# A change to a kernel

A Trainium2 kernel in raw Bass. Each change is traced through the code before it is run; then its result is given, and at the end why.

## The inputs

From the reference program:

~~~python
kernel_name = 'mk_gnn_preln_d4_gnn_r8_a684e5'
~~~

The reference program's inputs, by name, type and shape:

~~~text
x: float32 [12500, 32]
src: int32 [400000]
dst: int32 [400000]
edge_attr_16: float32 [400000, 16]
edge_weight: float32 [400000]
L0_gnn_W1f: float32 [80, 64]
L0_gnn_b1f: float32 [64]
L0_gnn_W2f: float32 [64, 32]
L0_gnn_b2f: float32 [32]
L0_gnn_W1b: float32 [80, 64]
L0_gnn_b1b: float32 [64]
L0_gnn_W2b: float32 [64, 32]
L0_gnn_b2b: float32 [32]
L0_gnn_W1n: float32 [64, 64]
L0_gnn_b1n: float32 [64]
L0_gnn_W2n: float32 [64, 32]
L0_gnn_b2n: float32 [32]
L2_gnn_eps: float32 [1]
L3_gnn_W1: float32 [32, 64]
L3_gnn_b1: float32 [64]
L3_gnn_W2: float32 [64, 32]
L3_gnn_b2: float32 [32]
~~~

## The kernel

This version passes the check below. Parts that the changes do not touch are left out, as marked.

~~~python
from contextlib import ExitStack
import numpy as np
import concourse.bass as bass
from concourse import mybir
F32 = mybir.dt.float32
BF16 = mybir.dt.bfloat16
FP8 = mybir.dt.float8e4
I32 = mybir.dt.int32
ALU = mybir.AluOpType
ACT = mybir.ActivationFunctionType
AX = mybir.AxisListType.X
P = 128
# ... lines 13 to 32 left out
def build(nc, a, out, n_nodes, n_edges):
# ... lines 34 to 40 left out
    SPANS = max(NC // SPAN_CHUNKS, 1)
    BLOCKS = -(-n_nodes // P)
    assert BLOCKS % 2 == 0 and BLOCKS * CHUNK <= BANK
# ... lines 44 to 47 left out
    RECORDS = BLOCKS * STRIDE
    assert CAPACITY <= 256 or n_nodes < 12500
    PIECES = max(d for d in range(1, 8) if BLOCKS % d == 0)
    PIECE = BLOCKS // PIECES
# ... lines 52 to 70 left out
    counts = [dram(f"counts{lo}", [hi - lo, P, BLOCKS, SPAN // 4]) for lo, hi in HALVES]
    local_table = dram("local_table", [BLOCKS, P, DEEP * SPANS * 2])
    row_edges = dram("row_edges", [P, 1])
    worst_rank = dram("worst_rank", [P, CHUNK])
    feats = [dram(f"feats{n}", [BLOCKS * P, D]) for n in range(4)]
# ... lines 76 to 81 left out
    with ctx:
        def sb(name, shape, dt=F32, c=ctx):
            return c.enter_context(nc.sbuf_tensor(name, shape, dt))
        def sem(name, c=ctx):
            return c.enter_context(nc.semaphore(name))
# ... lines 87 to 97 left out
        before = sb("before", [P, P])
# ... lines 99 to 124 left out
        emptied = sem("emptied")
        with ExitStack() as c:
# ... lines 127 to 130 left out
            z_ready, filled, made, v = (sem(n) for n in ("z_ready", "filled", "made", "const_v"))
            IOTAS = 3 + (SPANS > 1)
            with nc.Block() as block:
# ... lines 134 to 170 left out
                def _(sp):
# ... lines 172 to 175 left out
                    tails = [(pre_dst[n_nodes:n_nodes + P], P)] + [(t[n_nodes:BLOCKS * P], D) for t in feats] * (BLOCKS * P > n_nodes)
# ... lines 177 to 179 left out
                    sp.dma_start(records[0:RECORDS].rearrange("(p b r) c -> p b (r c)", p=P, b=BLOCKS),
                                 empty.ap().bitcast(F32).to_broadcast([P, BLOCKS, STRIDE // P * WORDS])).then_inc(emptied, DMA)
        with ExitStack() as c:
# ... lines 183 to 198 left out
            loaded, v, stored, back, spanned, based = (
                sem(n) for n in ("idx_loaded", "idx_v", "idx_stored", "idx_back", "idx_spanned", "idx_based"))
            HEAD = (SPANS - 1) * SPAN_CHUNKS
            with nc.Block() as block:
# ... lines 203 to 230 left out
                def _(dve):
# ... lines 232 to 236 left out
                    step(nc.vector.tensor_reduce(chunk_low[:, :], by_chunk, AX, ALU.min))
                    step(nc.vector.tensor_reduce(chunk_high[:, :], by_chunk, AX, ALU.max))
                    step(nc.vector.tensor_copy(src_f[:, :, :], src_i[:, :, :]))
                    step(nc.vector.tensor_copy(src_t[:, :, :], src_f[:, :, :].rearrange("g p t -> g t p")))
                    step(nc.vector.tensor_reduce(low[:, :], chunk_low[:, :], AX, ALU.min))
                    step(nc.vector.tensor_reduce(high[:, :], chunk_high[:, :], AX, ALU.max))
# ... lines 243 to 247 left out
                    for row, out_, op in ((low_row, span_low, ALU.min), (high_row, span_high, ALU.max)):
                        if HEAD:
                            step(nc.vector.tensor_reduce(out_[:, 0:SPANS - 1], row[:, 0:HEAD].rearrange("o (s c) -> o s c", s=SPANS - 1), AX, op))
                        step(nc.vector.tensor_reduce(out_[:, SPANS - 1:SPANS], row[:, HEAD:NC], AX, op))
# ... lines 252 to 258 left out
                    step(nc.vector.tensor_reduce(widest_span[:, :], span_high[:, :], AX, ALU.max))
# ... lines 260 to 271 left out
                    step(nc.vector.tensor_reduce(widest[:, :], extent[:, :], AX, ALU.max))
# ... lines 273 to 277 left out
        def layernorm(step, act_done, dve_ready, n, t):
            mean, var, xc, sq = t
            step(nc.vector.tensor_reduce(mean[:, :], x[:, :, :], AX, ALU.add))
# ... lines 281 to 283 left out
            step(nc.vector.tensor_reduce(var[:, :], sq[:, :, :], AX, ALU.add))
# ... lines 285 to 299 left out
        with ExitStack() as c:
# ... lines 301 to 308 left out
            w_in, v, ready, rooted, s_cols, s_tr, s_feat, s_mm, s_out, s_st = (sem(n) for n in names)
            with nc.Block() as block:
                @block.sync
                def _(sp):
# ... lines 313 to 315 left out
                    with sp.Fori(0, TURNS) as i:
                        sp.wait_ge(s_out, i * 2 + 2)
                        for n, table in enumerate((pre_src, pre_dst)):
                            sp.dma_start(table[0:n_nodes].rearrange("(p j) f -> p j f", p=LANES)[:, bass.ds(i * QUAD, QUAD)],
# ... lines 320 to 322 left out
                def _(dve):
                    step = Chain(dve, v)
                    layernorm(step, rooted, ready, 1, t)
                    with dve.Fori(0, TURNS) as i:
                        nc.vector.tensor_copy(cols[:, :, :], h[:, bass.ds(i * QUAD, QUAD), :]).then_inc(s_cols, 1)
# ... lines 328 to 352 left out
        def node_mlp(tag, given, k, w1, b1, w2, fn, taken):
            with ExitStack() as c:
# ... lines 355 to 364 left out
                w_in, s_cols, s_tr, s_feat, s_hid, s_act, s_mm, s_out, s_turn = (sem(f"{tag}_{n}") for n in names)
                with nc.Block() as block:
# ... lines 367 to 372 left out
                    def _(dve):
                        with dve.Fori(0, TURNS) as i:
                            nc.vector.tensor_copy(cols[:, :, :], given[:, bass.ds(i * QUAD, QUAD), :]).then_inc(s_cols, 1)
# ... lines 376 to 378 left out
                            nc.vector.tensor_copy(taken[:, bass.ds(i * QUAD, QUAD), :],
# ... lines 380 to 403 left out
        def window_rows(sp, table, base):
            return table[bass.ds(base, WINDOW)]
        def fetch_base(eng, g):
            at = base_row[0:1, g:g + 1] if isinstance(g, int) else base_row[0:1, bass.ds(g, 1)]
            return eng.value_load(at, min_val=0, max_val=n_nodes - 1)
        def at_group(table, g):
            return table[g] if isinstance(g, int) else table[bass.ds(g, 1)].rearrange("o p t -> (o p) t")
        def row_group(table, g, first=0, count=TILES):
            flat = table.rearrange("g t p -> g (t p)")
            one = flat[g:g + 1] if isinstance(g, int) else flat[bass.ds(g, 1)]
# ... lines 414 to 420 left out
        def merge_steps(dve, s, count, cols, row, same, earlier, twin, away, to_row, rest=6):
# ... lines 422 to 427 left out
            add(nc.vector.tensor_reduce(twin[:, :], earlier[:, :, :], AX, ALU.add), 3)
# ... lines 429 to 431 left out
        def general_sum(c, tag, table, total, width, weights):
# ... lines 433 to 443 left out
            p_merged = c.enter_context(nc.psum_tensor(f"{tag}_g_p", [P, BANK], F32))
            g_got, g_added = sem(f"{tag}_g_got"), sem(f"{tag}_g_added")
            g_in, g_step, g_merged, g_copied, g_free, g_turn = stage = [
                sem(f"{tag}_g_{n}", c) for n in ("in", "step", "merged", "copied", "free", "turn")]
            loads = 4 if weights is not None else 3
            steps = 8 if weights is not None else 7
            def sync(sp):
                with sp.Fori(0, NG) as g:
                    for m in range(CHUNKS):
                        part = slice(m * CHUNK, (m + 1) * CHUNK)
                        sp.wait_ge(g_free, g * CHUNKS + (m + 1))
                        sp.dma_start(src_i[:, :], at_group(a["src"], g)[:, part]).then_inc(g_in, DMA)
                        sp.dma_start(cols[:, :], at_group(dst_cols, g)[:, part]).then_inc(g_in, DMA)
                        sp.dma_start(flat(same_row[:, :, :]), row_group(dst_rows, g, m * CHUNK, CHUNK)).then_inc(g_in, DMA)
                        if weights is not None:
                            sp.dma_start(wgt[:, :], at_group(weights, g)[:, part]).then_inc(g_in, DMA)
            def gpsimd(pool):
                pool.sem_inc(g_free, 1)
                with pool.Fori(0, NG) as g:
                    for m in range(CHUNKS):
                        n = g * CHUNKS + m
                        pool.wait_ge(g_in, n * (loads * DMA) + loads * DMA)
                        pool.sem_inc(g_turn, 1)
                        for t in range(CHUNK):
                            nc.gpsimd.indirect_dma_start(
                                out=got[:, t, 0:D], out_offset=None, in_=table,
                                in_offset=bass.IndirectOffsetOnAxis(ap=src_i[:, t:t + 1], axis=0)).then_inc(g_got, DMA)
                        pool.wait_ge(g_copied, n + 1)
                        pool.sem_inc(g_turn, 1)
                        for t in range(CHUNK):
                            nc.gpsimd.indirect_dma_start(
                                out=total, out_offset=bass.IndirectOffsetOnAxis(ap=to_row[:, t:t + 1], axis=0),
                                in_=merged[:, t, :], in_offset=None, compute_op=ALU.add).then_inc(g_added, DMA)
                            pool.wait_ge(g_added, n * (CHUNK * DMA) + (t + 1) * DMA)
                            pool.sem_inc(g_turn, 1)
                        pool.sem_inc(g_free, 1)
            def vector(dve):
                with dve.Fori(0, NG) as g:
                    for m in range(CHUNKS):
                        n = g * CHUNKS + m
                        dve.wait_ge(g_in, n * (loads * DMA) + loads * DMA)
                        nc.vector.memset(got[:, :, D:D + 1], 1.0).then_inc(g_step, 1)
                        merge_steps(dve, g_step, n * steps + 1, cols[:, :], same_row, same, earlier, twin, away, to_row)
                        if weights is not None:
                            dve.wait_ge(g_got, n * (CHUNK * DMA) + CHUNK * DMA)
                            nc.vector.tensor_tensor(got[:, :, 0:D], got[:, :, 0:D],
                                                    wgt[:, :].unsqueeze(2).to_broadcast([P, CHUNK, D]), ALU.mult).then_inc(g_step, 1)
                        dve.wait_ge(g_merged, n + 1)
                        nc.vector.tensor_copy(merged[:, :, :], p_merged[:, 0:CHUNK * width].rearrange(
                            "p (t w) -> p t w", t=CHUNK)).then_inc(g_copied, 1)
            def tensor(pe):
                with pe.Fori(0, NC) as n:
                    pe.wait_ge(g_got, n * (CHUNK * DMA) + CHUNK * DMA)
                    pe.wait_ge(g_step, n * steps + steps)
                    for t in range(CHUNK):
                        last = nc.tensor.matmul(p_merged[:, t * width:(t + 1) * width], same[:, t, :],
                                                got[:, t, 0:width], start=True, stop=True)
                    last.then_inc(g_merged, 1)
            def scalar(act):
                act.sem_inc(g_turn, 1)
            return sync, gpsimd, vector, tensor, scalar, stage
        def weighted_sum(tag, table, total, weights):
            with ExitStack() as c:
                LOADS = 3
                src_i = [sb(f"{tag}_src{k}", [P, TILES], I32, c=c) for k in range(2)]
                local = [sb(f"{tag}_local{k}", [P, TILES], c=c) for k in range(2)]
                wgt = [sb(f"{tag}_wgt{k}", [P, TILES], c=c) for k in range(2)]
                got = [sb(f"{tag}_got{k}", [P, TILES, D], c=c) for k in range(2)]
                hot = [sb(f"{tag}_hot{k}", [P, TILES, WINDOW], c=c) for k in range(2)]
                old = [sb(f"{tag}_old{k}", [WINDOW, D], c=c) for k in range(2)]
                new = [sb(f"{tag}_new{k}", [WINDOW, D], c=c) for k in range(2)]
                p_sum = [c.enter_context(nc.psum_tensor(f"{tag}_p{k}", [WINDOW, BANK], F32)) for k in range(2)]
                s_got = [sem(f"{tag}_got{k}") for k in range(2)]
                s_in, s_hot, s_summed, s_used, s_old = ([sem(f"{tag}_{n}{k}", c) for k in range(2)]
                                                       for n in ("in", "hot", "summed", "used", "old"))
                s_stored, s_turn = sem(f"{tag}_stored", c), sem(f"{tag}_turn", c)
                BIN = DEEP * SPANS
                RING = 5 if SPANS % 5 == 0 else 2
                place = [sb(f"{tag}_place{k}", [P, DEEP, SPANS, 2], c=c) for k in range(2)]
                place_b = [sb(f"{tag}_place_b{k}", [P, DEEP, SPANS, 2], BF16, c=c) for k in range(2)]
# ... lines 524 to 532 stand in the diff
                g_sync, g_gpsimd, g_vector, g_tensor, g_scalar, g_stage = general_sum(c, tag, table, total, D, weights)
                half = BLOCKS // 2
                assert half <= PAIRS or n_nodes < 12500
                KEPT = len(HALVES) * DMA
                BOTH = min(half, PAIRS)
                with nc.Block() as block:
                    @block.sync
                    def _(sp):
                        def load(k, g, i):
                            sp.wait_ge(s_summed[k], i + 1)
                            sp.dma_start(src_i[k][:, :], at_group(a["src"], g)).then_inc(s_in[k], DMA)
                            sp.dma_start(local[k][:, :], at_group(local_cols, g)).then_inc(s_in[k], DMA)
                            sp.dma_start(wgt[k][:, :], at_group(weights, g)).then_inc(s_in[k], DMA)
                        def add_window(k, g, i):
                            base = fetch_base(sp, g)
                            rows = window_rows(sp, total, base)
                            sp.dma_start(old[k][:, :], rows).then_inc(s_old[k], DMA)
                            sp.wait_ge(s_used[k], i + 2)
                            sp.dma_start(rows, new[k][:, :]).then_inc(s_stored, DMA)
                            sp.wait_ge(s_stored, (g + 1) * DMA)
                            sp.sem_inc(s_turn, 1)
                        def load_block(k, b, turn):
                            sp.wait_ge(s_to, (turn + 1) * SPANS)
                            table = local_table[b] if isinstance(b, int) else local_table[bass.ds(b % BLOCKS, 1)].rearrange("o p n -> (o p) n")
                            sp.dma_start(place[k][:, :, :, :].rearrange("p d s w -> p (d s w)"), table).then_inc(s_place[k], DMA)
                        def fast():
                            load(0, 0, 0)
                            load_block(0, 0, 0)
                            with sp.Fori(0, BOTH) as i:
                                for k in range(2):
                                    load(1 - k, i * 2 + (k + 1), i + k)
                                    load_block(1 - k, i * 2 + (k + 1), i * 2 + (k + 1))
                                    add_window(k, i * 2 + k, i)
                            if BOTH < half:
                                with sp.Fori(BOTH, half) as i:
                                    for k in range(2):
                                        load_block(1 - k, i * 2 + (k + 1), i * 2 + (k + 1))
                            if BOTH < PAIRS:
                                with sp.Fori(BOTH, PAIRS) as i:
                                    for k in range(2):
                                        load(1 - k, i * 2 + (k + 1), i + k)
                                        add_window(k, i * 2 + k, i)
                            add_window(0, NG - 1, PAIRS)
                            sp.wait_ge(s_place[0], (half + 1) * DMA)
                            sp.wait_ge(s_most, 1)
                            sp.dma_start(row_edges, most[:, :]).then_inc(s_row_most, DMA)
                            sp.wait_ge(s_row_most, DMA)
                            sp.dma_start(row_most[:, :], row_edges.rearrange("p o -> o p")).then_inc(s_row_most, DMA)
                        both_paths(sp, all_fit, fast, lambda: g_sync(sp))
                    @block.gpsimd
                    def _(pool):
                        def gather(k, i):
                            pool.wait_ge(s_in[k], i * (LOADS * DMA) + LOADS * DMA)
                            pool.sem_inc(s_turn, 1)
                            for t in range(TILES):
                                nc.gpsimd.indirect_dma_start(
                                    out=got[k][:, t, :], out_offset=None, in_=table,
                                    in_offset=bass.IndirectOffsetOnAxis(ap=src_i[k][:, t:t + 1], axis=0)).then_inc(s_got[k], DMA)
                        def fast():
                            with pool.Fori(0, PAIRS) as i:
                                gather(0, i)
                                gather(1, i)
                            gather(0, PAIRS)
                        both_paths(pool, all_fit, fast, lambda: g_gpsimd(pool))
                    @block.vector
                    def _(dve):
                        def one_hot(k, i):
                            dve.wait_ge(s_in[k], i * (LOADS * DMA) + LOADS * DMA)
                            nc.vector.tensor_tensor(
                                hot[k][:, :, :], column[:, 0:WINDOW].unsqueeze(1).to_broadcast([P, TILES, WINDOW]),
                                local[k][:, :].unsqueeze(2).to_broadcast([P, TILES, WINDOW]), ALU.is_equal).then_inc(s_hot[k], 1)
                        def weigh(k, i):
                            dve.wait_ge(s_got[k], i * (TILES * DMA) + TILES * DMA)
                            nc.vector.tensor_tensor(got[k][:, :, :], got[k][:, :, :],
                                                    wgt[k][:, :].unsqueeze(2).to_broadcast([P, TILES, D]), ALU.mult).then_inc(s_hot[k], 1)
                        def add_old(k, i):
# ... lines 609 to 618 stand in the diff
                                place_b[k][:, :, :, 0:1].rearrange("p d s o -> p (d s) o").to_broadcast([P, BIN, P]), ALU.is_equal).then_inc(s_from, 1)
                            for s in range(SPANS):
                                dve.wait_ge(s_count, b * SPANS + (s + 1))
                                for d in range(DEEP):
                                    last = nc.vector.tensor_scalar(to_hot[(k * SPANS + s) % RING][:, d, :], column_b[:, :],
                                                                   place[k][:, d, s, 1:2], None, ALU.is_equal)
# ... lines 625 to 630 stand in the diff
                            with dve.Fori(0, BOTH) as i:
                                for k in range(2):
                                    weigh(k, i)
                                    one_hot(1 - k, i + k)
                                    one_hot_block(k, i * 2 + k, i)
                                    add_old(k, i)
                            if BOTH < half:
                                with dve.Fori(BOTH, half) as i:
                                    for k in range(2):
                                        one_hot_block(k, i * 2 + k, i)
                            if BOTH < PAIRS:
                                with dve.Fori(BOTH, PAIRS) as i:
                                    for k in range(2):
                                        weigh(k, i)
                                        one_hot(1 - k, i + k)
# ... lines 646 to 654 stand in the diff
                            step(nc.vector.tensor_copy(dense[:, :], held[:, :]))
                        def general():
                            nc.vector.tensor_copy(dense[:, :], all_fit[:, :])
                            g_vector(dve)
                        both_paths(dve, all_fit, fast, general)
                    @block.scalar
                    def _(act):
                        def copy_block(k, b, turn):
                            act.wait_ge(s_kept[k], turn * KEPT + KEPT)
                            for s in range(SPANS):
# ... lines 665 to 676 stand in the diff
                                for k in range(2):
                                    copy_block(k, i * 2 + k, i)
                            for k in range(2):
                                act.wait_ge(s_kept[k], (half + 1) * KEPT)
                        both_paths(act, all_fit, fast, lambda: g_scalar(act))
                    @block.tensor
                    def _(pe):
                        def sum_group(k, i):
                            pe.wait_ge(s_got[k], i * (TILES * DMA) + TILES * DMA)
                            pe.wait_ge(s_hot[k], i * 2 + 2)
                            pe.wait_ge(s_used[k], i + 1)
                            for t in range(TILES):
                                last = nc.tensor.matmul(p_sum[k][:, 0:D], hot[k][:, t, :], got[k][:, t, :],
                                                        start=t == 0, stop=t == TILES - 1)
                            last.then_inc(s_summed[k], 1)
                        def count_block(k, b):
                            pe.wait_ge(s_from, b * 2 + 2)
# ... lines 694 to 700 stand in the diff
                                last.then_inc(s_count, 1)
                        def fast():
                            pe.sem_inc(s_count, RING)
                            for k in range(2):
                                pe.sem_inc(s_summed[k], 1)
                            with pe.Fori(0, BOTH) as i:
                                for k in range(2):
                                    sum_group(k, i)
                                    count_block(k, i * 2 + k)
                            if BOTH < half:
                                with pe.Fori(BOTH, half) as i:
                                    for k in range(2):
                                        count_block(k, i * 2 + k)
                            if BOTH < PAIRS:
                                with pe.Fori(BOTH, PAIRS) as i:
                                    for k in range(2):
                                        sum_group(k, i)
# ... lines 718 to 724 stand in the diff
                parts = sb(f"{tag}_parts", [P, BLOCKS, SPLIT], BF16, c=c)
                piece = [sb(f"{tag}_piece{q}", [P, PIECE, SPAN], FP8, c=c) for q in range(PIECES)]
                wide = sb(f"{tag}_wide", [SPLIT, SPAN], c=c)
                QUARTERS = SPAN // P
                old = sb(f"{tag}_old", [P, QUARTERS, width], c=c)
                new = sb(f"{tag}_new", [P, QUARTERS, width], c=c)
                p_wide = c.enter_context(nc.psum_tensor(f"{tag}_p_wide", [SPLIT, SPAN], F32))
                p_node = c.enter_context(nc.psum_tensor(f"{tag}_p_node", [P, BANK], F32))
                s_piece = [sem(f"{tag}_piece{q}", c) for q in range(PIECES)]
                s_feat, s_parts, s_used, s_copied, s_node, s_old, s_new, s_stored, s_turn = stage = [
                    sem(f"{tag}_{n}", c) for n in ("feat", "parts", "used", "copied", "node", "old", "new", "stored", "turn")]
                g_sync, g_gpsimd, g_vector, g_tensor, g_scalar, g_stage = general_sum(c, tag, table[0:n_nodes], total, width, None)
                with nc.Block() as block:
                    @block.sync
                    def _(sp):
                        def fast():
                            sp.dma_start(feat[:, :, :], table.rearrange("(b p) f -> p b f", p=P)).then_inc(s_feat, DMA)
                            for span_table, (lo, hi) in zip(counts, HALVES):
                                with sp.Fori(lo, hi) as s:
                                    for q in range(PIECES):
                                        sp.wait_ge(s_used, s * PIECES + (q + 1))
                                        sp.dma_start(piece[q].ap().bitcast(F32), span_table[bass.ds(s - lo, 1), :, q * PIECE:(q + 1) * PIECE, :].rearrange(
                                            "o p b n -> (o p) b n")).then_inc(s_piece[q], DMA)
                        both_paths(sp, dense, fast, lambda: g_sync(sp))
                    @block.gpsimd
                    def _(pool):
                        both_paths(pool, dense, lambda: pool.sem_inc(s_turn, 1), lambda: g_gpsimd(pool))
                    @block.vector
                    def _(dve):
                        def fast():
                            step = Chain(dve, s_parts)
                            dve.wait_ge(s_feat, DMA)
                            for n in range(PARTS):
                                part = parts[:, :, n * D:(n + 1) * D]
                                step(nc.vector.tensor_copy(part, feat[:, :, :]))
                                if n < PARTS - 1:
                                    step(nc.vector.tensor_tensor(feat[:, :, :], feat[:, :, :], part, ALU.subtract))
                            step(nc.vector.memset(parts[:, :, PARTS * D:SPLIT], 1.0))
                            with dve.Fori(0, SPANS) as s:
                                dve.wait_ge(s_node, s + 1)
                                dve.wait_ge(s_old, s * DMA + DMA)
                                nc.vector.tensor_tensor(new[:, :, :], p_node[:, 0:QUARTERS * width].rearrange("p (q w) -> p q w", q=QUARTERS),
                                                        old[:, :, :], ALU.add).then_inc(s_new, 1)
                        both_paths(dve, dense, fast, lambda: g_vector(dve))
                    @block.scalar
                    def _(act):
                        def fast():
                            with act.Fori(0, SPANS) as s:
                                base = act.value_load(span_row[0:1, bass.ds(s, 1)], min_val=0, max_val=n_nodes - 1)
                                rows = total[bass.ds(base, SPAN)].rearrange("(q p) w -> p q w", p=P)
                                act.dma_start(old[:, :, :], rows).then_inc(s_old, DMA)
                                act.wait_ge(s_used, s * PIECES + 2 * PIECES)
                                nc.scalar.activation(wide[:, :], p_wide[:, :], ACT.Copy).then_inc(s_copied, 1)
                                act.wait_ge(s_new, s + 1)
                                act.dma_start(rows, new[:, :, :]).then_inc(s_stored, DMA)
                                act.wait_ge(s_stored, s * DMA + DMA)
                                act.sem_inc(s_turn, 1)
                        both_paths(act, dense, fast, lambda: g_scalar(act))
                    @block.tensor
                    def _(pe):
                        def fast():
                            pe.sem_inc(s_used, PIECES)
                            pe.wait_ge(s_parts, 2 * PARTS)
                            with pe.Fori(0, SPANS) as s:
                                for q in range(PIECES):
                                    pe.wait_ge(s_piece[q], s * DMA + DMA)
                                    pe.sem_inc(s_turn, 1)
                                    for b in range(PIECE):
                                        last = nc.tensor.matmul(p_wide[:, :], parts[:, q * PIECE + b, :], piece[q][:, b, :],
                                                                start=q == 0 and b == 0, stop=q == PIECES - 1 and b == PIECE - 1)
                                    last.then_inc(s_used, 1)
                                pe.wait_ge(s_copied, s + 1)
                                for q in range(QUARTERS):
                                    last = nc.tensor.matmul(p_node[:, q * width:(q + 1) * width], wide[:, q * P:(q + 1) * P],
                                                            gather_parts[:, 0:width], start=True, stop=True)
                                last.then_inc(s_node, 1)
                        both_paths(pe, dense, fast, lambda: g_tensor(pe))
                cleared([*s_piece, *stage, *g_stage])
        BANKS = [(0, 3), (3, CHUNK)]
        def flat(ap):
# ... lines 805 to 824 left out
        with ExitStack() as c:
# ... lines 826 to 836 left out
            own = [sb(f"e_own{k}", [P, CHUNK, BLOCKS], BF16, c=c) for k in range(2)]
            ranked = sb("e_ranked", [P, CHUNK, BLOCKS], c=c)
# ... lines 839 to 841 left out
            carry = sb("e_carry", [1, BLOCKS], BF16, c=c)
# ... lines 843 to 857 left out
            s_in, s_got, s_used, s_old = ([sem(f"e_{n}{k}", ctx if n == "got" else c) for k in range(2)]
                                           for n in ("in", "got", "used", "old"))
            s_recs = [sem(f"e_recs{q}") for q in range(2)]
            (s_w, s_const, s_hot_t, s_step, s_hidden, s_relu, s_flow, s_flowed, s_summed, s_ranked, s_carried, s_sent,
             s_stored, s_turn, s_worst, s_split) = (sem(f"e_{n}", c) for n in (
# ... lines 863 to 868 left out
            s_fits, s_turn_v, s_worst_in = (sem(f"e_{n}", c) for n in ("fits", "worst_step", "worst_in"))
            WEIGHTS = 4 + 2 * (2 + CHUNK)
            with nc.Block() as block:
                @block.sync
                def _(sp):
# ... lines 874 to 883 left out
                    def attributes(g):
                        return a["edge_attr_16"][g] if isinstance(g, int) else a["edge_attr_16"][bass.ds(g, 1)].rearrange("o f n -> (o f) n")
# ... lines 886 to 919 left out
                def _(pool):
                    def gather(k, t):
                        nc.gpsimd.indirect_dma_start(
                            out=got[k][:, t, :], out_offset=None, in_=pre_src,
                            in_offset=bass.IndirectOffsetOnAxis(ap=src_i[k][:, t:t + 1], axis=0)).then_inc(s_got[k], DMA)
                    def group(k, i, following):
# ... lines 926 to 928 left out
                        for m in range(CHUNKS):
# ... lines 930 to 939 left out
                            for t in range(CHUNK):
                                nc.gpsimd.indirect_dma_start(
                                    out=records, out_offset=bass.IndirectOffsetOnAxis(ap=to_row[j % SLOTS][:, t:t + 1], axis=0),
# ... lines 943 to 960 left out
                def _(dve):
# ... lines 962 to 973 left out
                    def chunk(k, m, i):
# ... lines 975 to 984 left out
                        nc.vector.tensor_tensor(own[q][:, :, :], column[:, 0:BLOCKS].unsqueeze(1).to_broadcast([P, CHUNK, BLOCKS]),
                                                bins[k][:, part].unsqueeze(2).to_broadcast([P, CHUNK, BLOCKS]), ALU.is_equal).then_inc(s_step, 1)
# ... lines 987 to 996 left out
                        shape = [P, CHUNK, BLOCKS]
                        add(nc.vector.tensor_tensor(ranked[:, :, :], p_rank[:, 0:CHUNK * BLOCKS].rearrange("p (t b) -> p t b", t=CHUNK),
                                                    own[q][:, :, :], ALU.mult))
                        add(nc.vector.tensor_reduce(rank[:, :], ranked[:, :, :], AX, ALU.add))
                        add(nc.vector.scalar_tensor_tensor(out=slot[:, :], in0=rank[:, :], scalar=float(SPANS), in1=starts[k][:, part],
                                                           op0=ALU.mult, op1=ALU.add))
                        at = span_no[:, n:n + 1] if isinstance(n, int) else span_no[:, bass.ds(n, 1)]
# ... lines 1004 to 1031 left out
                    step(nc.vector.tensor_reduce(top[:, :], worst_row[:, :], AX, ALU.max))
# ... lines 1033 to 1037 left out
                def _(act):
                    act.wait_ge(s_w, WEIGHTS * DMA)
                    def chunk(k, m, i):
# ... lines 1041 to 1043 left out
                        at = keep[0:1, n:n + 1] if isinstance(n, int) else keep[0:1, bass.ds(n, 1)]
                        nc.scalar.activation(carry[:, :], p_carry[:, 0:BLOCKS], ACT.Copy, scale=at).then_inc(s_carried, 1)
# ... lines 1046 to 1067 left out
                def _(pe):
                    pe.wait_ge(s_w, WEIGHTS * DMA)
                    pe.wait_ge(s_const, 2)
                    def chunk(k, m, i):
# ... lines 1072 to 1076 left out
                        counted = p_rank[:, 0:CHUNK * BLOCKS].rearrange("p (t b) -> p t b", t=CHUNK)
                        nc.tensor.matmul(counted, ones[0:1, :], carry[0:1, :].unsqueeze(1).to_broadcast([1, CHUNK, BLOCKS]), start=True, stop=False)
                        for t in range(CHUNK):
                            nc.tensor.matmul(counted[:, t, :], behind[:, :], own[q][:, t, :], start=False, stop=False)
                        for t in range(CHUNK - 1):
                            nc.tensor.matmul(counted[:, t + 1:CHUNK, :], ones[:, :],
                                             own[q][:, t:t + 1, :].to_broadcast([P, CHUNK - 1 - t, BLOCKS]), start=False, stop=t == CHUNK - 2)
                        nc.tensor.matmul(p_carry[:, 0:BLOCKS], ones[0:1, 0:1], carry[0:1, :], start=True, stop=False)
                        for t in range(CHUNK):
                            last = nc.tensor.matmul(p_carry[:, 0:BLOCKS], ones[:, 0:1], own[q][:, t, :], start=False, stop=t == CHUNK - 1)
# ... lines 1087 to 1114 left out
        with ExitStack() as c:
# ... lines 1116 to 1140 left out
            s_in = [sem(f"s_in{k}", c) for k in range(2)]
            g_got, g_added = ([sem(f"g_{n}{d}") for d in range(2)] for n in ("got", "added"))
            s_hot, s_total, s_taken, s_local, s_wide, s_copied = (
                sem(f"s_{n}", c) for n in ("hot", "total", "taken", "local", "wide", "copied"))
            s_stored = [sem(f"s_stored{k}", c) for k in range(2)]
            g_w, g_step, g_relu, g_flow, g_flowed, g_copied, g_free, g_turn = (
                sem(f"g_{n}", c) for n in ("weights", "step", "relu", "flow", "flowed", "copied", "free", "turn"))
            g_in, g_zeroed, g_merged, g_hidden = s_in[0], s_hot, s_total, s_taken
            g_loads = 7
            half = BLOCKS // 2
            WEIGHTS = 2 + 2 * (2 + CHUNK)
            with nc.Block() as block:
                @block.sync
                def _(sp):
                    def block_records(b):
                        return records[bass.ds(b * STRIDE, STRIDE)].rearrange("(d p s) c -> p d (s c)", d=DEEP, p=P)
                    def fast():
# ... lines 1158 to 1161 left out
                        with sp.Fori(0, half) as i:
                            for k in range(2):
                                sp.wait_ge(s_local, i * 2 + (k + 1))
                                sp.wait_ge(s_wide, i * 2 + (k + 1))
                                following = (i * 2 + (k + 2)) % BLOCKS
                                sp.dma_start(slot(k), block_records(following)).then_inc(s_in[k], DMA)
                                sp.wait_ge(s_taken, i * 2 + (k + 1))
                                sp.dma_start(bwd_sum[bass.ds((i * 2 + k) * P, P)], total[k][:, :]).then_inc(s_stored[k], DMA)
                                sp.dma_start(local_table[bass.ds(i * 2 + k, 1)].rearrange("o p n -> (o p) n"),
                                             local[k][:, :, :, :].rearrange("p d s w -> p (d s w)")).then_inc(s_stored[k], DMA)
                        for k in range(2):
                            sp.wait_ge(s_stored[k], (BLOCKS + 2) * DMA)
                        for k in range(2):
                            sp.wait_ge(s_in[k], (half + 1) * DMA)
                    def general():
# ... lines 1177 to 1184 left out
                        with sp.Fori(0, NG) as g:
                            features = a["edge_attr_16"][bass.ds(g, 1)].rearrange("o f n -> (o f) n")
# ... lines 1187 to 1196 left out
                def _(pool):
                    def fast():
                        pool.sem_inc(g_turn, 1)
                    def general():
                        pool.sem_inc(g_free, 1)
                        with pool.Fori(0, NG) as g:
                            for m in range(CHUNKS):
# ... lines 1204 to 1206 left out
                                for t in range(CHUNK):
                                    for d, table in enumerate((pre_src, pre_dst[0:n_nodes])):
                                        nc.gpsimd.indirect_dma_start(
                                            out=got[d][:, t, :], out_offset=None, in_=table,
                                            in_offset=bass.IndirectOffsetOnAxis(ap=g_ints[d][:, t:t + 1], axis=0)).then_inc(g_got[d], DMA)
                                pool.wait_ge(g_copied, n * 2 + 2)
                                pool.sem_inc(g_turn, 1)
                                for t in range(CHUNK):
                                    for d, table in enumerate((bwd_sum, fwd_general)):
                                        nc.gpsimd.indirect_dma_start(
                                            out=table, out_offset=bass.IndirectOffsetOnAxis(ap=to_row[d][:, t:t + 1], axis=0),
# ... lines 1218 to 1249 left out
                def _(act):
                    def fast():
                        for k in range(2):
                            act.sem_inc(s_stored[k], 2 * DMA)
                        with act.Fori(0, half) as i:
                            for k in range(2):
# ... lines 1256 to 1259 left out
                                nc.scalar.activation(wide[:, :], p_wide[k][:, 0:P], ACT.Copy).then_inc(s_copied, 1)
# ... lines 1261 to 1275 left out
                def _(pe):
                    def fast():
                        with pe.Fori(0, half) as i:
                            for k in range(2):
# ... lines 1280 to 1286 left out
                                pe.wait_ge(s_copied, i * 2 + (k + 1))
# ... lines 1288 to 1307 left out
            cleared([*s_in, s_hot, s_total, s_taken, *s_stored, s_local, s_wide, s_copied, g_w, g_step, g_relu, g_flow, g_flowed, g_copied, g_free, g_turn])
        with ExitStack() as c:
# ... lines 1310 to 1312 left out
            p_in, v = sem("part_in"), sem("part_v")
# ... lines 1314 to 1330 left out
            v, ready, rooted, stored = (sem(n) for n in ("n1_v", "n1_ready", "n1_root", "n1_stored"))
# ... lines 1332 to 1350 left out
        def node_step(tag, constants, kept, ops, roots, total, width=D):
            with ExitStack() as c:
# ... lines 1353 to 1355 left out
                s_in, v, ready, rooted, stored = (sem(f"{tag}_{n}") for n in ("sums_in", "v", "ready", "root", "stored"))
# ... lines 1357 to 1399 left out
        with ExitStack() as keep:
# ... lines 1401 to 1413 left out
            v, stored = sem("n5_v"), sem("n5_stored")
# ... lines 1415 to 1451 left out
~~~

## The check

Each version is built for the chip and then run in the instruction-level simulator with its race detector on. The run must end, and the outputs must be finite and agree with the reference within bounds. A version can fail by a data race, a semaphore race, a deadlock, NaN or inf, wrong values, a read of memory that it has not written, or a refusal by the build. The simulator fills memory that was never written with NaN and refuses most reads of bytes that still belong to an earlier tile.

## Change 1, to the kernel above

~~~diff
--- before.py
+++ after.py
@@ -524,9 +524,10 @@
                 from_hot = [sb(f"{tag}_from_hot{k}", [P, DEEP, SPANS, P], BF16, c=c) for k in range(2)]
                 to_hot = [sb(f"{tag}_to_hot{r}", [P, DEEP, SPAN], BF16, c=c) for r in range(RING)]
                 counted = [sb(f"{tag}_counted{k}", [P, SPANS, SPAN], FP8, c=c) for k in range(2)]
-                edges = sb(f"{tag}_edges", [P, BLOCKS, SPANS], c=c)
+                edges = [sb(f"{tag}_edges{k}", [P, SPANS], c=c) for k in range(2)]
+                most_edges = sb(f"{tag}_most_edges", [P, SPANS], c=c)
                 most, row_most, held = sb(f"{tag}_most", [P, 1], c=c), sb(f"{tag}_row_most", [1, P], c=c), sb(f"{tag}_held", [1, 1], c=c)
-                s_most, s_row_most = sem(f"{tag}_most", c), sem(f"{tag}_row_most", c)
+                s_most, s_row_most, s_noted = (sem(f"{tag}_{n}", c) for n in ("s_most", "s_row_most", "noted"))
                 p_count = [c.enter_context(nc.psum_tensor(f"{tag}_p_count{r}", [P, BANK], F32)) for r in range(RING)]
                 s_place, s_kept = ([sem(f"{tag}_{n}{k}", c) for k in range(2)] for n in ("place", "kept"))
                 s_from, s_to, s_count, s_copied = (sem(f"{tag}_{n}", c) for n in ("from", "to", "count", "copied"))
@@ -609,10 +610,15 @@
                             dve.wait_ge(s_summed[k], i + 2)
                             dve.wait_ge(s_old[k], i * DMA + DMA)
                             nc.vector.tensor_tensor(new[k][:, :], p_sum[k][:, 0:D], old[k][:, :], ALU.add).then_inc(s_used[k], 1)
+                        def note_edges(k, b):
+                            dve.wait_ge(s_copied, b * SPANS + (SPANS + RING))
+                            dve.wait_ge(s_noted, b + 3)
+                            nc.vector.tensor_tensor(most_edges[:, :], most_edges[:, :], edges[k][:, :], ALU.max).then_inc(s_noted, 1)
                         def one_hot_block(k, b, turn):
                             dve.wait_ge(s_place[k], turn * DMA + DMA)
                             dve.wait_ge(s_count, b * SPANS + RING)
                             nc.vector.tensor_copy(place_b[k][:, :, :, :], place[k][:, :, :, :]).then_inc(s_from, 1)
+                            note_edges(k, b)
                             dve.wait_ge(s_from, b * 2 + 1)
                             nc.vector.tensor_tensor(
                                 from_hot[k][:, :, :, :].rearrange("p d s e -> p (d s) e"), column_s[:, :].unsqueeze(1).to_broadcast([P, BIN, P]),
@@ -625,6 +631,9 @@
                                 last.then_inc(s_to, 1)
                         def fast():
                             dve.sem_inc(s_to, 2 * SPANS)
+                            nc.vector.memset(most_edges[:, :], 0.0).then_inc(s_noted, 1)
+                            for k in range(2):
+                                nc.vector.memset(edges[k][:, :], 0.0).then_inc(s_noted, 1)
                             for k in range(2):
                                 dve.sem_inc(s_used[k], 1)
                             one_hot(0, 0)
@@ -646,9 +655,11 @@
                                         add_old(k, i)
                             weigh(0, PAIRS)
                             add_old(0, PAIRS)
-                            dve.wait_ge(s_copied, BLOCKS * SPANS + RING)
+                            for k in range(2):
+                                note_edges(k, BLOCKS + k)
+                            dve.wait_ge(s_noted, BLOCKS + 5)
                             step = Chain(dve, s_most)
-                            step(nc.vector.tensor_reduce(most[:, :], edges[:, :, :].rearrange("p b s -> p (b s)"), AX, ALU.max))
+                            step(nc.vector.tensor_reduce(most[:, :], most_edges[:, :], AX, ALU.max))
                             dve.wait_ge(s_row_most, 2 * DMA)
                             step(nc.vector.tensor_reduce(held[:, :], row_most[:, :], AX, ALU.max))
                             step(nc.vector.tensor_scalar(held[:, :], held[:, :], float(MOST), None, ALU.is_le))
@@ -665,12 +676,12 @@
                                 act.wait_ge(s_count, b * SPANS + (s + 1 + RING))
                                 act.sem_inc(s_turn, 1)
                                 nc.scalar.activation(counted[k][:, s, :], p_count[(k * SPANS + s) % RING][:, :], ACT.Copy,
-                                                     accum_out=edges[:, bass.ds(b, 1), s], saturate=True).then_inc(s_copied, 1)
-                            act.wait_ge(s_copied, b * SPANS + (SPANS + RING))
+                                                     accum_out=edges[k][:, s:s + 1], saturate=True).then_inc(s_copied, 1)
+                            act.wait_ge(s_copied, b * SPANS + (3 * SPANS + RING))
                             for table, (lo, hi) in zip(counts, HALVES):
                                 act.dma_start(table[:, :, bass.ds(b, 1), :].rearrange("s p o n -> p (s o) n"), counted[k].ap().bitcast(F32)[:, lo:hi, :]).then_inc(s_kept[k], DMA)
                         def fast():
-                            act.sem_inc(s_copied, RING)
+                            act.sem_inc(s_copied, 2 * SPANS + RING)
                             for k in range(2):
                                 act.sem_inc(s_kept[k], KEPT)
                             with act.Fori(0, half) as i:
@@ -694,7 +705,7 @@
                             for s in range(SPANS):
                                 r = (k * SPANS + s) % RING
                                 pe.wait_ge(s_to, b * SPANS + (s + 1 + 2 * SPANS))
-                                pe.wait_ge(s_copied, b * SPANS + (s + 1))
+                                pe.wait_ge(s_copied, b * SPANS + (s + 1 + 2 * SPANS))
                                 for d in range(DEEP):
                                     last = nc.tensor.matmul(p_count[r][:, :], from_hot[k][:, d, s, :], to_hot[r][:, d, :],
                                                             start=d == 0, stop=d == DEEP - 1)
@@ -718,7 +729,7 @@
                             sum_group(0, PAIRS)
                         both_paths(pe, all_fit, fast, lambda: g_tensor(pe))
                 cleared([*s_in, *s_hot, *s_summed, *s_used, *s_old, s_stored, s_turn, *s_place, *s_kept, s_from, s_to,
-                         s_count, s_copied, s_most, s_row_most, *g_stage])
+                         s_count, s_copied, s_most, s_row_most, s_noted, *g_stage])
         def counted_sum(tag, table, total, width):
             with ExitStack() as c:
                 feat = sb(f"{tag}_feat", [P, BLOCKS, D], c=c)
~~~

### Trace

1. The hunks in order.
 - Allocation: `edges` goes from one `[P, BLOCKS, SPANS]` buffer to two `[P, SPANS]` buffers. `most_edges` `[P, SPANS]` is new. Semaphore `s_noted` is new, and two semaphores take the names `{tag}_s_most` and `{tag}_s_row_most`.
 - Vector: `note_edges(k, b)` is new and is called inside `one_hot_block`.
 - Vector `fast` head: three memsets, each incrementing `s_noted`.
 - Vector `fast` tail: two more `note_edges` calls, a wait on `s_noted`, and a reduce over `most_edges`.
 - Scalar: `accum_out` goes to `edges[k][:, s:s+1]`. The wait after the loop and the initial increment of `s_copied` grow by `2 * SPANS`.
 - Tensor: the `s_copied` wait grows by `2 * SPANS`.
 - `cleared` receives `s_noted`.

2. Are the shifted `s_copied` counts consistent? Write S for SPANS and R for RING. The scalar engine starts with `act.sem_inc(s_copied, 2 * SPANS + RING)` and adds S per block.
 - After block b the value is 2S + R + (b+1)S = bS + 3S + R, exactly the scalar wait `b * SPANS + (3 * SPANS + RING)`.
 - Block 0 gives 3S+R, block 1 gives 4S+R, and the last block (BLOCKS-1) gives (BLOCKS+2)S+R.
 - The tensor wait `b * SPANS + (s + 1 + 2 * SPANS)` asks for bS+s+1-R finished copies. The old wait, with base R, asked for the same number.
 - With R = 5, b = 0, s = 4 the wait is 2S+5, met by the initial increment. At the sixth count it is 2S+6, which needs the first copy out of that `p_count` slot.
 PSUM reuse is therefore ordered as before.

3. Does `note_edges` read a finished block? It waits `s_copied >= b * SPANS + (SPANS + RING)`. Minus the base 2S+R, that is (b-1)S copies, so blocks 0 to b-2 are finished.
 - At b = 0 the requirement is S+R, already met; `edges[0]` holds the memset zeros.
 - At b = 1 it is 2S+R, met by the initial increment; `edges[1]` holds zeros.
 - At b = 2 it is 3S+R, so block 0 is copied and `edges[0]` holds its sums.
 - At b = 7 it is 8S+R, so blocks 0 to 5 are copied, and `edges[1]` holds block 5.
 The buffer index k is the parity of b, since the calls pass `i * 2 + k`. The block read is b-2, of the same parity.

4. Can the scalar engine overwrite `edges[k]` while the vector engine still reads it?
 - Block b writes `edges[k]` only after `act.wait_ge(s_count, b * SPANS + (s + 1 + RING))`, so after the tensor engine has counted span s of block b.
 - `count_block` first waits `s_from >= b * 2 + 2`. The second of those increments belongs to the `from_hot` compare of block b.
 - In `one_hot_block` that compare is issued after `note_edges(k, b)` on the same vector engine. The Trainium skill's PSUM page says the vector queue is strict FIFO, and the vector page says the next op does not start until the pipe empties.
 - The skill's warning on that page is that this does not protect a same-engine read-after-write. Here the concern is an earlier read finishing before a later instruction signals. `to_hot` uses the same property: several `tensor_scalar` writes, and only `last.then_inc(s_to, 1)` signals.
 So the read of block b-2's sums ends before block b's accumulator write. The write of block b+1 goes to the other buffer.

5. Are the same-engine hazards on `most_edges` and the memsets closed?
 - The three memsets bring `s_noted` to 3. Note b waits `s_noted >= b + 3`: 3 at b = 0, 4 at b = 1, 10 at b = 7.
 - Each note adds 1, so each wait needs every earlier note to have finished. The in-place max thus has a semaphore between successive read-modify-writes, as the read-after-write warning requires.
 - Only the vector engine increments `s_noted`, so no second source can meet a wait early.
 - The memset of `edges[k]` precedes the scalar writes: note 0 waits for all three memsets, and `from_hot` of block 0 follows it.

6. Is the tail right? The calls are b = BLOCKS and b = BLOCKS+1.
 - The `s_copied` requirements are (BLOCKS+1)S+R and (BLOCKS+2)S+R. The second is exactly the final total, so it is reachable and complete.
 - BLOCKS is asserted even, so `edges[0]` holds block BLOCKS-2 and `edges[1]` holds BLOCKS-1.
 - The `s_noted` waits are BLOCKS+3 and BLOCKS+4. The final wait is BLOCKS+5 = 3 + BLOCKS + 2.
 - The loops call `one_hot_block` for i in 0..BOTH and BOTH..half with both k, so BLOCKS times.
 The reduce then sees the max over every block and span. Zero as a starting value is harmless because edge counts are not negative.

7. Can the new wait inside `one_hot_block` close a cycle? At block b the vector engine waits for the copies of block b-2.
 - Just before, it already waits `s_count >= b * SPANS + RING`, so the tensor engine has finished block b-1.
 - The remaining copies of b-2 need only the scalar engine: `s_count`, already given, and `s_kept[k]`, fed by its own DMAs two blocks earlier.
 - Neither depends on block b's `from_hot`, and `add_old` and `weigh` are not awaited by copies.
 Block 2 waits for block 0's copies, whose sources are issued and independent. No cycle appears.

8. Operands and build.
 - `edges[k][:, s:s+1]` is `[P, 1]` fp32 SBUF, the same kind of accumulator output as before. Before, `edges` had no printed initialisation, so the accumulator output must replace its destination rather than add to old contents.
 - `tensor_tensor` max over two fp32 SBUF `[P, SPANS]` tensors starting at partition 0 is ordinary vector work.
 - Space goes from BLOCKS*S to 3S words, so it shrinks for BLOCKS of at least 4.
 - One extra semaphore is taken in scope `c`; the total cannot be formed from the printed lines.
 - The names `{tag}_s_most` and `{tag}_noted` collide with nothing printed.

9. Clearing: `s_noted` is in the `cleared` list beside `s_most`. On the general path it stays zero, and no wait on it runs there.

10. Weighing. The counts balance at first, middle and last blocks. The riskiest new access is the scalar accumulator write into a reused `edges[k]` against the vector max of the sums from two blocks earlier. It is closed by `pe.wait_ge(s_from, b * 2 + 2)`, because the signalling compare follows the note in the vector queue. The remaining doubt is the unseen semaphore total and the detector's treatment of same-engine completion order. The forecast is a pass.

Verdict before the run: it passes the check (chance of passing: 90 in 100).

### Result

The version passed the check.

## Why change 1 passed

A near version failed with a data race:

~~~text
RaceCondition: Single-core race (core 0)
READ(l1_most_edges) without proper synchronization with prior op WRITE(l1_most_edges) which is DVE instruction #9842, but this READ is only synchronized with DVE instructions through #9841.
Prior Instruction I-6007 : DVE Memset out=[dt.float32@l1_most_edges_set:[[25, 128], [1, 25]]] mode=Const constant=0 
Current Instruction I-6047 : DVE TensorTensor wait:S[l1_copied]>=R[DVE_tmp_6044] out=[dt.float32@l1_most_edges_set:[[25, 128], [1, 25]]] in=[dt.float32@l1_most_edges_set:[[25, 128], [1, 25]], dt.float32@l1_edges0_set:[[25, 128], [1, 25]]] op=AluOpType.max  update:S[l1_noted]++1
~~~

From that version to this one:

~~~diff
--- before.py
+++ after.py
@@ -613,4 +613,5 @@
                         def note_edges(k, b):
                             dve.wait_ge(s_copied, b * SPANS + (SPANS + RING))
+                            dve.wait_ge(s_noted, b + 3)
                             nc.vector.tensor_tensor(most_edges[:, :], most_edges[:, :], edges[k][:, :], ALU.max).then_inc(s_noted, 1)
                         def one_hot_block(k, b, turn):
@@ -631,7 +632,7 @@
                         def fast():
                             dve.sem_inc(s_to, 2 * SPANS)
-                            nc.vector.memset(most_edges[:, :], 0.0)
+                            nc.vector.memset(most_edges[:, :], 0.0).then_inc(s_noted, 1)
                             for k in range(2):
-                                nc.vector.memset(edges[k][:, :], 0.0)
+                                nc.vector.memset(edges[k][:, :], 0.0).then_inc(s_noted, 1)
                             for k in range(2):
                                 dve.sem_inc(s_used[k], 1)
@@ -657,5 +658,5 @@
                             for k in range(2):
                                 note_edges(k, BLOCKS + k)
-                            dve.wait_ge(s_noted, BLOCKS + 2)
+                            dve.wait_ge(s_noted, BLOCKS + 5)
                             step = Chain(dve, s_most)
                             step(nc.vector.tensor_reduce(most[:, :], most_edges[:, :], AX, ALU.max))
~~~

The easiest place to break was the vector engine's read-modify-write of `most_edges`, first against its own memset. `note_edges` reads what an earlier instruction of the same engine wrote, and the Trainium skill's VectorE page says the DRAIN does not make a same-engine read-after-write safe without a semaphore.

`dve.wait_ge(s_noted, b + 3)` supplies it. Three memsets give 3, so note 0 waits for all of them; note b also needs the b earlier notes. The tail notes wait for BLOCKS+3 and BLOCKS+4, the reduce for BLOCKS+5, which is 3 + BLOCKS + 2.

The near version had memsets without `.then_inc(s_noted, 1)` and notes waiting only on `s_copied`. Its message names that pair: Memset I-6007 (DVE #9842) and TensorTensor I-6047, ordered only through #9841. The `s_copied` wait of note 0, SPANS+RING, is met by the scalar engine's initial `2 * SPANS + RING`, so it orders no vector write.

Later loop notes were likely ordered there through `s_count` and `s_from`; the second tail note followed the first with only its own `s_copied` wait between them, which the first note does not raise (not run).

The trace in hindsight. The forecast was right. Step 5 decided it: it names the read-after-write on `most_edges` and recounts 3, 4 and 10. No step's numbers are false: 2S+R base, 8S+R at b = 7 and BLOCKS+5 all recount. Step 4 is incomplete where it cites "the next op does not start until the pipe empties": the page adds that an instruction that is not held starts earlier. Step 10 ranked the `edges[k]` reuse as riskiest, while the near run broke at `most_edges`, which step 5 had closed. Step 8's replacing accumulator was an inference, and its semaphore total rested on left-out lines. The pass settles the build and the detector's view of `edges[k]`, not the chip.

To carry over. When a change adds a running maximum kept in one buffer by one engine, check that a wait or an explicit drain orders the initial memset and each update before the next read, and that this order does not rest on a wait on another engine's counter that is already met by its initial increment.
